# A change to a kernel

A Trainium2 kernel in raw Bass. Each change is traced through the code before it is run; then its result is given, and at the end why.

## The inputs

The reference program's inputs, by name, type and shape:

~~~text
L0_attn_x: float32 [2, 2048, 256]
L0_attn_W_w: float32 [768, 256]
L0_attn_W_b: float32 [768]
L0_attn_proj_w: float32 [256, 256]
L0_attn_proj_b: float32 [256]
L0_attn_ln_g: float32 [256]
L0_attn_ln_b: float32 [256]
L0_attn_rpb: float32 [1023, 16]
L0_ffn_W_Q: float32 [256, 256]
L0_ffn_W_K: float32 [256, 256]
L0_ffn_W_O: float32 [256, 256]
L0_ffn_W_inv: float32 [256, 256]
L0_ffn_V_fwd: float32 [8, 256, 64]
L0_ffn_W_fwd: float32 [8, 256, 64]
L0_ffn_U_fwd: float32 [8, 256, 64]
L0_ffn_b_fwd: float32 [8, 256]
L0_ffn_V_inv: float32 [8, 256, 64]
L0_ffn_W_inv_exp: float32 [8, 256, 64]
L0_ffn_U_inv: float32 [8, 256, 64]
L0_ffn_b_inv: float32 [8, 256]
L0_ffn_router_w1: float32 [256, 256]
L0_ffn_router_b1: float32 [256]
L0_ffn_router_w2: float32 [8, 256]
L0_ffn_router_b2: float32 [8]
L0_ffn_alpha_bi: float32 []
L0_ffn_expert_bias: float32 [8]
L1_attn_log_A: float32 [256, 16]
L1_attn_D_skip: float32 [256]
L1_attn_dt_bias: float32 [256]
L1_attn_W_dt: float32 [256, 256]
L1_attn_b_dt: float32 [256]
L1_attn_W_B: float32 [4096, 256]
L1_attn_b_B: float32 [4096]
L1_attn_W_C: float32 [4096, 256]
L1_attn_b_C: float32 [4096]
L1_ffn_wg1: float32 [256, 64]
L1_ffn_bg1: float32 [64]
L1_ffn_wg2: float32 [64, 40]
L1_ffn_bg2: float32 [40]
L1_ffn_We: float32 [20, 256, 256]
L1_ffn_be: float32 [20, 256]
~~~

## The kernel

This version passes the check below. Parts that the changes do not touch are left out, as marked.

~~~python
from contextlib import ExitStack
import concourse.bass as bass
import concourse.mybir as mybir
ALU = mybir.AluOpType
ACT = mybir.ActivationFunctionType
AX = mybir.AxisListType.X
F32 = mybir.dt.float32
BF16 = mybir.dt.bfloat16
F32R = mybir.dt.float32r
U32 = mybir.dt.uint32
I32 = mybir.dt.int32
P = 128
B, S, D = 2, 2048, 256
NTOK = B * S
KT = D // P
CH = 512
# ... lines 17 to 28 left out
class Steps:
    def __init__(self, eng, sem):
        self.eng, self.sem, self.base, self.n = eng, sem, 0, 0
# ... lines 32 to 35 left out
    def go(self, ins):
        ins.then_inc(self.sem, 1)
        self.n += 1
    def wait(self):
        self.eng.wait_ge(self.sem, self.base + self.n)
# ... lines 41 to 56 left out
    def sem(self, name):
        return self.nc.alloc_semaphore(f"{self.prefix}_{name}")
# ... lines 59 to 109 left out
        for step in range(STEPS):
# ... lines 111 to 141 left out
def phase_attention(nc, t):
    t.rows = [nc.dram_tensor(f"moe_sorted{h}", (GROUP_LIST[h] * P, D), F32).ap() for h in range(len(GROUP_LIST))]
    with nc.cleanup_on_exit(), ExitStack() as ctx:
        sp = Space(nc, ctx, "att")
# ... lines 146 to 161 left out
        hidden = sp.sb("hidden", [P, CH])
# ... lines 163 to 206 left out
        def _(eng):
# ... lines 208 to 267 left out
            eng.dma_start(hidden[:, CH - P:CH], t.squares[:, 2]).then_inc(const_loaded, 16)
# ... lines 269 to 286 left out
            for p in range(PAIRS):
# ... lines 288 to 294 left out
                for h, n in BLANKS[2 * p:2 * p + 2]:
                    eng.dma_start(t.rows[h].rearrange("(n p) d -> p n d", p=P)[:, TPC * n:TPC * (n + 1), :],
                                  hidden[:, 0:D].unsqueeze(1).to_broadcast([P, TPC, D])).then_inc(blank_stored, 16)
# ... lines 298 to 301 left out
        def _(eng):
# ... lines 303 to 309 left out
            def round_stack(p):
                eng.wait_ge(stage_loaded, 192 * (p + 1))
                after(eng, s2_ready, NP2 * (p - 2))
                for n, dst in enumerate((ks, qs)):
                    nc.gpsimd.tensor_copy(dst[p % 3][0:P // 2 + ROWS, :], stage[1 - n][0:P // 2 + ROWS, :]).then_inc(stack_ready, 1)
# ... lines 315 to 343 left out
            def add_bias(u):
                two = t.v_sb[:, 2 * u:2 * u + 2, :]
                eng.wait_ge(v_copied, u + 1)
                nc.gpsimd.tensor_tensor(two, two, t.bv_in.to_broadcast([P, 2, D]), ALU.add).then_inc(v_done, 1)
# ... lines 348 to 519 left out
        def _(eng):
# ... lines 521 to 529 left out
            def copy_out(p):
# ... lines 531 to 533 left out
                nc.scalar.copy(oT[0][:], o_ps[:, 0]).then_inc(oT_ready[0], 1)
# ... lines 535 to 540 left out
            def read_upper(use, u):
# ... lines 542 to 544 left out
                for dst in (t.high_in[:, at].bitcast(F32R), t.low_in[:, at]):
                    ins = nc.scalar.activation(dst, o_ps[:, use % 2], ACT.Identity, bias=t.bqk_in[:, 2 * n + 1:2 * n + 2])
# ... lines 547 to 549 left out
            def read_values(use, u):
                eng.wait_ge(use_ready, use + 1)
                nc.scalar.copy(t.v_sb[:, 2 * u:2 * u + 2, :], o_ps[:, use % 2].rearrange("p (j d) -> p j d", j=2)).then_inc(v_copied, 1)
# ... lines 553 to 575 left out
        def _(eng):
            nc.vector.memset(stage[1][:], 1.0).then_inc(ones_set, 1)
            nc.vector.memset(hidden[:], 0.0).then_inc(ones_set, 1)
# ... lines 579 to 583 left out
            step(nc.vector.tensor_scalar(tab[:, 0, 0:RPB], tab[:, 0, 0:RPB], clamped[:, 0:1], float(HD), ALU.subtract, ALU.mult))
            step(nc.vector.tensor_scalar(tab[:, 1, P:P + RPB], tab[:, 1, P:P + RPB], clamped[:, 0:1], float(HD), ALU.subtract, ALU.mult))
# ... lines 586 to 590 left out
            for u in range(HALVES):
                n = u % 2
                eng.wait_ge(high_ready, u + 1)
                nc.vector.scalar_tensor_tensor(out=t.low_in[:, u % SLOT], in0=s12[:, u % 4], scalar=t.bqk_in[:, 2 * n:2 * n + 1],
                                               in1=t.high_in[:, u % SLOT], op0=ALU.add, op1=ALU.subtract).then_inc(low_ready, 1)
# ... lines 596 to 599 left out
            for n, dst in enumerate((ks, qs)):
                nc.vector.tensor_copy(dst[0][0:P // 2 + ROWS, :], stage[1 - n][0:P // 2 + ROWS, :]).then_inc(stack_ready, 1)
                eng.wait_ge(stack_ready, n + 1)
            def largest(p, x, b):
# ... lines 604 to 610 left out
                else:
                    after(eng, s1_read, HID_FREE[at])
                    nc.vector.tensor_tensor_reduce(out=hid[HID[at]][:, 0:width], in0=piece, in1=hidden[:, CH - width:CH], scale=1.0, scalar=-3.0e38,
                                                   op0=ALU.add, op1=ALU.max, accum_out=most).then_inc(s1_read, 1)
# ... lines 615 to 619 left out
            def negate(p, n):
# ... lines 621 to 623 left out
                nc.vector.tensor_scalar(mxT[n][:], s1[0:2 * HALF, S1_BANK[at], 0:P], -1.0, None, ALU.mult).then_inc(s1_read, 1)
# ... lines 625 to 629 left out
            def normalise(p, b):
# ... lines 631 to 637 left out
                if b == 0:
                    nc.vector.tensor_tensor(out, view[:, :, :, 0:HD], rsum[:].unsqueeze(3).to_broadcast([P, 4, TPC, HD]),
                                            ALU.mult).then_inc(s1_read, 1)
                else:
                    for g in range(4):
                        ins = nc.vector.tensor_tensor(out[:, 3 - g], view[:, g, :, 0:HD],
                                                      rsum[:, g].unsqueeze(2).to_broadcast([P, TPC, HD]), ALU.mult)
# ... lines 645 to 682 left out
def phase_fused(nc, t):
    with nc.cleanup_on_exit(), ExitStack() as ctx:
        sp = Space(nc, ctx, "ffn")
        ident, idb = sp.sb("ident", [P, P]), sp.sb("idb", [P, P], BF16)
        router = sp.sb("router", [P, KT, 2 * NW])
        eps, one = sp.sb("eps", [P, 1]), sp.sb("one", [P, 1])
        place = Region(t.z_sb)
        raw = place(2, KT, CH)
# ... lines 691 to 696 left out
        lgT = raw[:, 1, 1]
# ... lines 698 to 711 left out
        pb, gain, bump = sp.sb("pb", [P, D]), sp.sb("gain", [P, D]), sp.sb("bump", [P, D])
        keep = sp.sb("keep", [P, NCH])
        x = sp.sb("x", [P, TPC, D])
        y = sp.sb("y", [P, TPC, D])
        x1 = sp.sb("x1", [P, TPC, D])
        oT = sp.sb("oT", [P, 2, KT, P])
        stats1 = sp.sb("stats1", [P, TPC, 6])
        mv1 = sp.sb("mv1", [P, 2, TPC, 2])
        std1, rstd1 = sp.sb("std1", [P, 2, TPC]), sp.sb("rstd1", [P, 2, TPC])
        less = sp.sb("less", [P, TPC])
        carry = sp.sb("carry", [P, KT])
        small = sp.sb("small", [P, 2, KT])
        alpha = sp.sb("alpha", [P, 1])
        b2, be = sp.sb("b2", [P, KE]), sp.sb("be", [P, KE])
        alphas = sp.sb("alphas", [NSP * NW, 1])
        pick = sp.sb("pick", [NSP * NW, 3])
        bopart = sp.sb("bopart", [NSP * NW, 3, D], BF16)
        work = sp.psum("work", [P, RING5, CH])
        o_ps = sp.psum("o_ps", [P, 2, CH])
        lg_ps = sp.psum("lg_ps", [P, CH])
        wq, wk, wi, vq, vk, wo, bias, u, wdt = t.folded
        iq, ik, raw0, whole = t.inner_q, t.inner_k, t.first_raw, t.whole
        sel = res[0:NSP * NW].rearrange("p t d -> p (t d)").rearrange("p (g q) -> p g q", g=NG)
        bo, borest, bosum = (ky[0:NSP * NW].rearrange("p k n -> p (k n)")[:, n * D:(n + 1) * D] for n in range(3))
        u_flat, o_flat, dt = t.u_flat, t.o_flat, t.dt_sb
        ident_loaded, inner_loaded, outer_loaded = sp.sem("ident_loaded"), sp.sem("inner_loaded"), sp.sem("outer_loaded")
        const_loaded, small_loaded, pool_set = sp.sem("const_loaded"), sp.sem("small_loaded"), sp.sem("pool_set")
# ... lines 739 to 745 stand in the diff
        act_read, dve_read = sp.sem("act_read"), sp.sem("dve_read")
        lg_ready, exp_ready = sp.sem("lg_ready"), sp.sem("exp_ready")
        shifted = sp.sem("shifted")
        wst_ready, wT_ps_ready, wT_ready = sp.sem("wst_ready"), sp.sem("wT_ps_ready"), sp.sem("wT_ready")
        ky_used = sp.sem("ky_used")
        o_ready, o_read = sp.sem("o_ready"), sp.sem("o_read")
        var_ready, std_ready = sp.sem("var_ready"), sp.sem("std_ready")
        x2_ready = sp.sem("x2_ready")
        x_lo_ready = sp.sem("x_lo_ready")
        abs_ready, expn_ready, corr_ready, log_ready = (sp.sem("abs_ready"), sp.sem("expn_ready"), sp.sem("corr_ready"),
                                                        sp.sem("log_ready"))
        dt_ready = sp.sem("dt_ready")
        idb_ready, dve_step = sp.sem("idb_ready"), sp.sem("dve_step")
        block = ctx.enter_context(nc.Block())
        jobs = []
        for m in range(KT):
            col = slice(m * P, (m + 1) * P)
            for c0, c1 in ((0, CH), (CH, WF)):
                jobs.append((iq[:, m, c0:c1], P, [wi[:, k, col] for k in range(KT)], [vq[:, 1, k, c0:c1] for k in range(KT)], 1.0, None))
            jobs.append((ik[:, m, :], P, [wi[:, k, col] for k in range(KT)], [vk[:, 1, k, :] for k in range(KT)], 1.0, None))
        INNER = len(jobs)
        for br in range(2):
            for m in range(KT):
                col = slice(m * P, (m + 1) * P)
                right = (lambda k: vq[:, 0, k]) if br == 0 else (lambda k: iq[:, k])
                for c0, c1 in ((0, CH), (CH, WF)):
                    jobs.append((None, P, [wq[:, k, col] for k in range(KT)], [right(k)[:, c0:c1] for k in range(KT)], 1.0,
                                 (t.aq_hi[:, br, m, c0:c1], t.aq_lo[:, br, m, c0:c1])))
                right = (lambda k: vk[:, 0, k]) if br == 0 else (lambda k: ik[:, k])
                jobs.append((None, P, [wk[:, k, col] for k in range(KT)], [right(k) for k in range(KT)], 1.0,
                             (t.ak_hi[:, br, m], t.ak_lo[:, br, m])))
            for g in range(GB):
                jobs.append((t.uo[:, br * GB + g], P, [u[:, br, k, g * P:(g + 1) * P] for k in range(KT)],
                             [wo[:, k] for k in range(KT)], alpha[:, 0:1] if br else 1.0, None))
        jobs.append((bo, NSP * NW, [bias[:, k] for k in range(KT)], [wo[:, k] for k in range(KT)], alphas[:, 0:1], None))
        splits = [n for n, j in enumerate(jobs) if j[5]]
        WEIGHED = {4: (0, 1), 5: (2, 3), 6: (4, 5), 7: (6, 7)}
        ORDER = [("hidden", 0), ("to", 0), ("hidden", 1), ("hidden", 2), ("proj", 0), ("to", 1), ("hidden", 3),
                 ("proj", 1), ("v", 0), ("w", 0), ("lgT", 0), ("v", 1), ("w", 1), ("x2T", 0), ("x2T", 1)]
        for g in range(2, NG):
            ORDER += [("v", g), ("w", g)]
            if g == 4:
                ORDER += [("dt", m) for m in range(KT)]
            ORDER += [("weight", n) for n in WEIGHED.get(g, ())]
# ... lines 790 to 796 stand in the diff
        PROLOGUE = [("to", 0), ("job", 0), ("job", 1), ("proj", 0), ("to", 1), ("job", 2), ("proj", 1)]
        PROLOGUE += [("job", n) for n in range(3, 18)] + [("x1T", 0), ("x1T", 1)] + [("job", n) for n in range(18, len(jobs))]
        EPILOGUE = [u for u in ORDER if u[0] in PREVIOUS]
        def reads(uses, who):
            return sum(who is None or READER[u[0]] == who for u in uses)
        def order_of(c):
            if c == BEFORE:
                return PROLOGUE
            if c == BEYOND:
                return EPILOGUE
            return [u for u in ORDER if u[0] not in (PREVIOUS if c == 0 else NEXT if c == LAST else ())]
        def count(c, use, who=None):
            mine = order_of(c)
            upto = reads(mine[:mine.index(use) + 1], who)
            return upto + sum(reads(order_of(n), who) for n in range(BEFORE, c))
        def filled(eng, c, use):
            eng.wait_ge(work_ready, count(c, use))
        def emptied(eng, c, use):
            if READER[use[0]] == "act":
                eng.wait_ge(act_read, count(c, use, "act"))
            else:
                eng.wait_ge(dve_read, count(c, use, "dve"))
        def bank(c, use):
            if c in (BEFORE, BEYOND):
                return order_of(c).index(use) % RING5
            return AT[use] % RING5
        def ps(c, use):
            return work[:, bank(c, use)]
        def bank_free(eng, c, use):
            mine = order_of(c)
            here = [u for u in mine[:mine.index(use)] if bank(c, u) == bank(c, use)]
            if here:
                emptied(eng, c, here[-1])
            elif 0 < c < BEYOND:
                emptied(eng, c - 1, [u for u in order_of(c - 1) if bank(c - 1, u) == bank(c, use)][-1])
# ... lines 832 to 835 left out
        def corr_at(c):
            return prod[:, KT:2 * KT] if c == BEYOND else raw[:, 0] if c == LAST else tokens(c + 1)
# ... lines 838 to 840 left out
        def _(eng):
            eng.dma_start(ident[:], t.ident).then_inc(ident_loaded, 16)
            for dst, src in ((wi, t.winv), (vq[:, 1], t.vq[:, 1]), (vk[:, 1], t.vk[:, 1])):
                eng.dma_start(dst, src).then_inc(inner_loaded, 16)
# ... lines 845 to 847 left out
            def load_res(c):
                eng.wait_ge(x1_ready, c + 1)
# ... lines 850 to 855 left out
            for dst, src in ((wp, t.wproj), (pb, t.bproj), (gain, t.ln_g), (bump, t.ln_b), (keep, t.keep)):
                eng.dma_start(dst[:], src).then_inc(const_loaded, 16)
            for dst, src in ((vk[:, 0], t.vk[:, 0]), (u, t.u)):
                eng.dma_start(dst, src).then_inc(outer_loaded, 16)
# ... lines 860 to 866 left out
        def _(eng):
            step = Steps(eng, pool_set)
            step(nc.gpsimd.memset(eps[:], EPS))
            step(nc.gpsimd.memset(one[:], 1.0))
            step(nc.gpsimd.memset(carry[:], 0.0))
            step(nc.gpsimd.memset(router[:], 0.0))
            eng.wait_ge(const_loaded, 16 * 5)
            def add_biases(p):
                eng.wait_ge(x_loaded, 16 * p + 16)
                after(eng, x1_ready, p)
                nc.gpsimd.tensor_tensor(y[:], x[:], pb[:].unsqueeze(1).to_broadcast([P, TPC, D]), ALU.add).then_inc(biased, 1)
                eng.wait_ge(biased, 2 * p + 1)
                nc.gpsimd.tensor_tensor(x[:], x[:], bump[:].unsqueeze(1).to_broadcast([P, TPC, D]), ALU.add).then_inc(biased, 1)
# ... lines 880 to 882 left out
        def _(eng):
            def exact(out, w_hi, w_lo, x_hi, x_lo, first, last):
                nc.tensor.matmul(out, w_hi, x_hi, start=first, stop=False)
                nc.tensor.matmul(out, w_hi, x_lo, start=False, stop=False)
                return nc.tensor.matmul(out, w_lo, x_hi, start=False, stop=last)
            def turn_o(c, n):
                for j in range(2):
                    at = (TPC * (c + 1) + 2 * n + j) * D
                    for k in range(KT):
                        mm = nc.tensor.transpose(ps(c, ("to", n))[:, (j * KT + k) * P:(j * KT + k + 1) * P], o_flat[:, ds(at + k * P, P)],
                                                 ident[:])
                mm.then_inc(work_ready, 1)
            def project(c, n):
                emptied(eng, c, ("to", n))
                for j in range(2):
                    for k in range(KT):
                        mm = nc.tensor.matmul(ps(c, ("proj", n))[:, j * D:(j + 1) * D], oT[:, j, k], wp[:, k], start=k == 0, stop=k == KT - 1)
                mm.then_inc(work_ready, 1)
            def turn_x1(c, k):
                eng.wait_ge(x1_ready, c + 2)
                for j in range(TPC):
                    mm = nc.tensor.transpose(ps(c, ("x1T", k))[:, j * P:(j + 1) * P], x1[:, j, k * P:(k + 1) * P], ident[:])
                mm.then_inc(work_ready, 1)
            def product(c, use, a_hi, a_lo, br, src, col):
                for k in range(KT):
                    mm = exact(ps(c, use), a_hi[:, br, k, col], a_lo[:, br, k, col], hi[:, src, k], lo[:, src, k], k == 0, k == KT - 1)
                mm.then_inc(work_ready, 1)
            def branch_logits(c):
                emptied(eng, c, ("hidden", 3))
                for q in range(2 * KT):
                    mm = nc.tensor.matmul(ps(c, ("lgT", 0))[32 * q:32 * q + 32], router[:, q % KT], hT[:, q // KT, q % KT],
                                          start=True, stop=True)
                mm.then_inc(work_ready, 1)
            def logits(c):
                emptied(eng, c, ("lgT", 0))
                after(eng, wT_ready, c)
                for j in range(TPC):
                    mm = nc.tensor.matmul(lg_ps[:, j * NW:(j + 1) * NW], lgT[:, j * P:(j + 1) * P], fold[:], start=True, stop=True)
                mm.then_inc(lg_ready, 1)
            def turn_x2(c, k):
                eng.wait_ge(x2_ready, c)
                for j in range(TPC):
                    mm = nc.tensor.transpose(ps(c, ("x2T", k))[:, j * P:(j + 1) * P], res[:, j, k * P:(k + 1) * P], ident[:])
                mm.then_inc(work_ready, 1)
            def step_size(c, m):
                eng.wait_ge(x_lo_ready, KT * c)
                col = slice(m * P, (m + 1) * P)
                for k in range(KT):
                    mm = exact(ps(c, ("dt", m)), t.wdt_hi[:, k, col], t.wdt_lo[:, k, col], x_hi[:, k], x_lo[:, k], k == 0, k == KT - 1)
# ... lines 932 to 940 left out
            def outputs(c):
                for j in range(TPC):
# ... lines 943 to 946 left out
                    for g in range(NG):
                        if j == 0:
                            emptied(eng, c, ("weight", g))
                        mm = nc.tensor.matmul(out_half(j), prod[:, g, tok], t.uo[:, g], start=False, stop=g == NG - 1)
                    mm.then_inc(o_ready, 1)
            def chunk(c):
                eng.wait_ge(lo_ready, 2 * c + 1)
                for use in order_of(c):
# ... lines 955 to 958 left out
                    if kind == "hidden":
                        product(c, use, t.aq_hi, t.aq_lo, g // 2, 0, slice(KR + g % 2 * P, KR + (g % 2 + 1) * P))
                    elif kind == "to":
                        turn_o(c, g)
                    elif kind == "proj":
                        project(c, g)
                    elif kind == "x1T":
                        turn_x1(c, g)
                    elif kind == "lgT":
# ... lines 968 to 972 left out
                    elif kind == "weight":
                        if g == 0:
                            eng.wait_ge(wT_ready, c + 1)
                        nc.tensor.matmul(ps(c, use), t.sel_sb[:, g], wT[:], start=True, stop=True).then_inc(work_ready, 1)
# ... lines 977 to 986 left out
            for use in PROLOGUE:
                kind, n = use
                bank_free(eng, BEFORE, use)
                if kind == "to":
                    turn_o(BEFORE, n)
                elif kind == "proj":
                    eng.wait_ge(const_loaded, 16 * 5)
                    project(BEFORE, n)
                elif kind == "x1T":
                    turn_x1(BEFORE, n)
                else:
# ... lines 998 to 1001 left out
                    if n == INNER + 3 * KT + GB:
                        emptied(eng, BEFORE, ("job", INNER - 1))
                    _, rows, left, right, _, _ = jobs[n]
                    for k in range(KT):
                        mm = nc.tensor.matmul(ps(BEFORE, use)[0:rows, 0:right[0].shape[-1]], left[k], right[k], start=k == 0, stop=k == KT - 1)
                    mm.then_inc(work_ready, 1)
            eng.wait_ge(act_read, reads(PROLOGUE, "act"))
            eng.wait_ge(dve_read, reads(PROLOGUE, "dve"))
# ... lines 1010 to 1013 left out
            emptied(eng, LAST, ("w", NG - 1))
# ... lines 1015 to 1017 left out
                step_size(BEYOND, m)
        @block.scalar
        def _(eng):
            eng.wait_ge(inner_loaded, 16 * 3)
            for dst, src in ((wq, t.wq), (vq[:, 0], t.vq[:, 0]), (wk, t.wk), (wo, t.wo), (bias, t.bffn)):
                eng.dma_start(dst, src).then_inc(outer_loaded, 16)
            eng.wait_ge(pool_set, 4)
            for dst, src in ((alpha[:], t.alpha), (alphas[:], t.alphas), (pick[:], t.pick), (router[:, :, 0:KE], t.w2),
                             (t.routerb[:], t.b1), (b2[:], t.b2), (be[:], t.be), (sel, t.sel), (t.count_sb[:], t.count),
                             (small[:, 0], t.b_dt), (small[:, 1], t.dt_bias), (wdt, t.w_dt)):
                eng.dma_start(dst, src).then_inc(small_loaded, 16)
            def read_o(c, n):
                if n > 0:
                    filled(eng, c, ("proj", n - 1))
                elif not (c == BEFORE):
                    filled(eng, c - 1, ("proj", 1))
                filled(eng, c, ("to", n))
                nc.scalar.copy(oT[:], ps(c, ("to", n)).rearrange("p (j k q) -> p j k q", j=2, k=KT)).then_inc(act_read, 1)
            def deviation1(c, n):
                eng.wait_ge(var1_ready, 2 * (c + 1) + n + 1)
                nc.scalar.activation(std1[:, n], mv1[:, n, :, 1], ACT.Sqrt, bias=eps[:]).then_inc(std1_ready, 1)
            def write_x1(c):
                eng.wait_ge(less_ready, c + 2)
                after(eng, res_loaded, 16 * (c + 1))
                for j in range(TPC):
                    ins = nc.scalar.activation(x1[:, j], y[:, j], ACT.Identity, bias=less[:, j:j + 1], scale=rstd1[:, 1, j:j + 1])
                ins.then_inc(x1_ready, 1)
            def read_x1(c, dst):
# ... lines 1046 to 1055 stand in the diff
                    filled(eng, c, ("w", NG - 1))
                nc.scalar.copy(hi[:, a], src[:, a]).then_inc(hi_ready, 1)
            def hidden(c, n):
                filled(eng, c, ("hidden", n))
                nc.scalar.activation(hT[:, n // 2, n % 2], ps(c, ("hidden", n)), ACT.Gelu,
                                     bias=t.routerb[:, n % 2:n % 2 + 1]).then_inc(act_read, 1)
            def read_logits(c):
                filled(eng, c, ("lgT", 0))
                eng.wait_ge(lo_ready, 2 * c + 2)
                after(eng, lg_ready, c)
                nc.scalar.copy(lgT[:], ps(c, ("lgT", 0))).then_inc(act_read, 1)
            def sums(c, g):
                filled(eng, c, ("w", g))
                after(eng, ky_used, NG * c + g - 1)
                nc.scalar.copy(ky[:, g % 2], ps(c, ("w", g))).then_inc(act_read, 1)
            def turned(c):
                eng.wait_ge(wT_ps_ready, c + 1)
                after(eng, o_ready, TPC * c)
                nc.scalar.copy(wT[:], lg_ps[0:NSP * NW, 0:CH // 2].bitcast(BF16)).then_inc(wT_ready, 1)
            def deviation(c):
                eng.wait_ge(var_ready, c)
                nc.scalar.activation(std[:], mv[:, :, 1], ACT.Sqrt, bias=eps[:]).then_inc(std_ready, 1)
            def read_x2(c):
                for k in range(KT):
                    filled(eng, c, ("x2T", k))
                    nc.scalar.copy(x_hi[:, k], ps(c, ("x2T", k)))
                    nc.scalar.copy(u_flat[:, ds(((c - 1) * KT + k) * CH, CH)], ps(c, ("x2T", k))).then_inc(act_read, 1)
            def add_bias(c):
# ... lines 1084 to 1086 left out
                for m in range(KT):
                    filled(eng, c, ("dt", m))
                    nc.scalar.activation(dt[:, m, ds((c - 1) * CH, CH)], ps(c, ("dt", m)), ACT.Identity,
                                         bias=t.dt_bias_sb[:, m:m + 1]).then_inc(act_read, 1)
# ... lines 1091 to 1093 left out
            def log_of(c):
                eng.wait_ge(corr_ready, c)
                nc.scalar.activation(expn_at(c), expn_at(c), ACT.Ln, bias=one[:]).then_inc(log_ready, 1)
            def chunk(c, first, last):
                for n in range(4):
                    hidden(c, n)
                    if not last and n in (0, 2):
# ... lines 1101 to 1103 left out
                for g in range(NG):
                    sums(c, g)
                    if g == 0:
                        read_logits(c)
                        if not last:
# ... lines 1109 to 1114 left out
                    if g == 3 and not last:
                        deviation1(c, 1)
                    if g == 4:
                        turned(c)
                        if not last:
# ... lines 1120 to 1122 left out
                        if not last:
                            read_x1(c, raw)
# ... lines 1125 to 1128 left out
                if not last:
                    for a in range(2):
                        round_hi(c, raw, a)
            for use in PROLOGUE:
                kind, n = use
                if kind == "to":
                    read_o(BEFORE, n)
                elif kind == "job":
# ... lines 1137 to 1142 left out
                    dst, rows, _, right, scale, parts = jobs[n]
                    filled(eng, BEFORE, use)
                    if parts:
                        s = splits.index(n)
                        after(eng, split, s - 1)
                        dst = whole[:, s % 2, 0:right[0].shape[-1]]
                    nc.scalar.activation(dst, ps(BEFORE, use)[0:rows, 0:right[0].shape[-1]], ACT.Identity, scale=scale).then_inc(act_read, 1)
                elif use == ("x1T", KT - 1):
# ... lines 1151 to 1161 left out
        def _(eng):
            step = Steps(eng, dve_step)
            def residual(c, n):
                eng.wait_ge(biased, 2 * (c + 1) + 1)
                filled(eng, c, ("proj", n))
                two = slice(2 * n, 2 * n + 2)
                nc.vector.tensor_tensor(y[:, two], ps(c, ("proj", n)).rearrange("p (j d) -> p j d", j=2), y[:, two], ALU.add).then_inc(dve_read, 1)
                emptied(eng, c, ("proj", n))
                for j in (2 * n, 2 * n + 1):
                    nc.vector.bn_stats(stats1[:, j], y[:, j])
            def moments(n):
                eng.drain()
                for j in range(TPC):
                    ins = nc.vector.bn_aggr(mv1[:, n, j], stats1[:, j])
                ins.then_inc(var1_ready, 1)
            def centre(c):
                eng.wait_ge(std1_ready, 2 * (c + 1) + 1)
                step(nc.vector.reciprocal(rstd1[:, 0], std1[:, 0]))
                for j in range(TPC):
                    step.go(nc.vector.scalar_tensor_tensor(out=y[:, j], in0=y[:, j], scalar=mv1[:, 0, j, 0:1], in1=gain[:],
                                                           op0=ALU.subtract, op1=ALU.mult))
            def scale(c):
                eng.wait_ge(biased, 2 * (c + 1) + 2)
                step.wait()
                for j in range(TPC):
                    step.go(nc.vector.scalar_tensor_tensor(out=y[:, j], in0=y[:, j], scalar=rstd1[:, 0, j:j + 1], in1=x[:, j],
                                                           op0=ALU.mult, op1=ALU.add))
            def spread(c):
                step.wait()
                eng.sem_inc(xl_used, 1)
                for j in range(TPC):
                    nc.vector.bn_stats(stats1[:, j], y[:, j])
                moments(1)
            def outer_norm(c):
                eng.wait_ge(std1_ready, 2 * (c + 1) + 2)
                step(nc.vector.reciprocal(rstd1[:, 1], std1[:, 1]))
# ... lines 1198 to 1208 stand in the diff
            def round_lo(c, src, a):
                eng.wait_ge(hi_ready, 2 * (c + 1) + a + 1)
                nc.vector.tensor_tensor(lo[:, a], src[:, a], hi[:, a].bitcast(F32), ALU.subtract).then_inc(lo_ready, 1)
            def multiply(c, g):
                emptied(eng, c, ("w", g))
                if g == 0:
                    after(eng, o_ready, TPC * c)
                nc.vector.tensor_tensor(prod[:, g], ps(c, ("v", g)), ky[:, g % 2], ALU.mult).then_inc(dve_read, 1)
                emptied(eng, c, ("v", g))
                eng.sem_inc(ky_used, 1)
            flat = lambda a: a.unsqueeze(2).to_broadcast([P, TPC * 2, KE])
            several = lambda a, n: a.unsqueeze(2).to_broadcast([P, TPC, n, NW])
            def shift(c):
                eng.wait_ge(lg_ready, c + 1)
                step(nc.vector.tensor_tensor(lg[:], lg_ps[:, 0:TPC * NW].rearrange("p (a k) -> p a k", k=KE),
                                             t.logitb[:].unsqueeze(1).to_broadcast([P, TPC * 2, KE]), ALU.add))
                step(nc.vector.tensor_reduce(red[:], lg[:], AX, ALU.max))
                nc.vector.tensor_tensor(lg[:], lg[:], flat(red[:]), ALU.subtract).then_inc(shifted, 1)
            def weights(c):
                eng.wait_ge(exp_ready, c + 1)
                step(nc.vector.tensor_reduce(red[:], lg[:], AX, ALU.add))
                step(nc.vector.tensor_tensor(den[:], red[:].rearrange("p (n b) -> p n b", b=2),
                                             t.count_sb[:, ds(c * TPC, TPC)].unsqueeze(2).to_broadcast([P, TPC, 2]), ALU.mult))
                step(nc.vector.reciprocal(inv[:], den[:].rearrange("p n b -> p (n b)")))
                step(nc.vector.tensor_tensor(wts[:].rearrange("p n (b k) -> p (n b) k", b=2), lg[:], flat(inv[:]), ALU.mult))
                after(eng, wT_ps_ready, c)
                step(nc.vector.tensor_copy(wst[:, :, 0:3], several(wts[:], 3)))
# ... lines 1236 to 1238 left out
            def weigh(c, g):
                filled(eng, c, ("weight", g))
                nc.vector.tensor_tensor(prod[:, g], ps(c, ("weight", g)), prod[:, g], ALU.mult).then_inc(dve_read, 1)
            def means(c):
                eng.wait_ge(res_loaded, 16 * c)
                for n in range(2):
                    eng.wait_ge(o_ready, TPC * (c - 1) + 2 * n + 2)
                    two = slice(2 * n, 2 * n + 2)
                    nc.vector.tensor_tensor(res[:, two], o_ps[:, n].rearrange("p (j d) -> p j d", j=2), res[:, two], ALU.add).then_inc(o_read, 1)
# ... lines 1248 to 1254 left out
            def normalise(c):
                eng.wait_ge(std_ready, c)
                step(nc.vector.reciprocal(rstd[:], std[:]))
                for j in range(TPC):
                    ins = nc.vector.tensor_scalar(res[:, j], res[:, j], mv[:, j, 0:1], rstd[:, j:j + 1], ALU.subtract, ALU.mult)
                ins.then_inc(x2_ready, 1)
                eng.wait_ge(x2_ready, c)
            def round_x2(c):
                for k in range(KT):
                    emptied(eng, c, ("x2T", k))
                    nc.vector.tensor_tensor(x_lo[:, k], u_flat[:, ds(((c - 1) * KT + k) * CH, CH)], x_hi[:, k].bitcast(F32),
                                            ALU.subtract).then_inc(x_lo_ready, 1)
            def minus_abs(c):
                emptied(eng, c, ("dt", KT - 1))
                pre = tokens(c - 1)
                nc.vector.scalar_tensor_tensor(out=expn_at(c), in0=pre, scalar=-1.0, in1=pre, op0=ALU.mult, op1=ALU.min).then_inc(abs_ready, 1)
            def correction(c):
                expn, corr = expn_at(c), corr_at(c)
                eng.wait_ge(expn_ready, c)
                step(nc.vector.tensor_scalar(corr, expn, 1.0, 1.0, ALU.add, ALU.subtract))
                nc.vector.tensor_tensor(corr, expn, corr, ALU.subtract).then_inc(corr_ready, 1)
                eng.wait_ge(corr_ready, c)
                step(nc.vector.scalar_tensor_tensor(out=corr, in0=tokens(c - 1), scalar=0.0, in1=corr, op0=ALU.max, op1=ALU.add))
            def softplus(c):
                eng.wait_ge(log_ready, c)
                nc.vector.tensor_tensor(tokens(c - 1), corr_at(c), expn_at(c), ALU.add).then_inc(dt_ready, 1)
                eng.wait_ge(dt_ready, c)
            def chunk(c, first, last):
                if not first:
                    means(c)
                if not last:
                    residual(c, 0)
                if not first:
                    normalise(c)
                if not last:
                    residual(c, 1)
                    moments(0)
                for g in range(NG):
                    multiply(c, g)
                    for n in WEIGHED.get(g, ()):
                        weigh(c, n)
                    if g == 0 and not last:
                        centre(c)
                    if g == 1:
                        shift(c)
                        if not last:
                            scale(c)
                    if g == 2:
                        if not first:
                            round_x2(c)
                        weights(c)
                        if not last:
                            spread(c)
                    if g == 3 and not last:
                        outer_norm(c)
                    if g == 4 and not first:
                        minus_abs(c)
                    if g == 5 and not first:
# ... lines 1313 to 1321 stand in the diff
            for b in range(2):
                nc.vector.tensor_tensor(fold[:, b * KE:(b + 1) * KE], ident[:, 64 * b:64 * b + KE], ident[:, 64 * b + 32:64 * b + 32 + KE],
                                        ALU.add).then_inc(idb_ready, 1)
            eng.wait_ge(pool_set, 4)
            eng.wait_ge(const_loaded, 16 * 5)
            for use in PROLOGUE:
                kind, n = use
                if kind == "proj":
                    residual(BEFORE, n)
                    if n == 1:
                        moments(0)
                        centre(BEFORE)
                        scale(BEFORE)
                        spread(BEFORE)
                elif kind == "job":
                    if n == INNER + 6:
                        outer_norm(BEFORE)
                    if jobs[n][5]:
                        s, (hi_part, lo_part) = splits.index(n), jobs[n][5]
                        src = whole[:, s % 2, 0:hi_part.shape[-1]]
                        emptied(eng, BEFORE, use)
                        step(nc.vector.tensor_copy(hi_part, src))
                        nc.vector.tensor_tensor(lo_part, src, hi_part.bitcast(F32), ALU.subtract).then_inc(split, 1)
                elif use == ("x1T", KT - 1):
                    running_sum(BEFORE, raw0)
            for a in range(2):
                round_lo(BEFORE, raw0, a)
            eng.wait_ge(small_loaded, 16 * 12)
            step(nc.vector.tensor_tensor(t.logitb[:], b2[:], be[:], ALU.add))
            step(nc.vector.tensor_copy(t.sel_sb[:], sel))
            step(nc.vector.tensor_tensor(t.dt_bias_sb[:], small[:, 0], small[:, 1], ALU.add))
            step(nc.vector.tensor_copy(t.wdt_hi[:], wdt))
            step(nc.vector.tensor_tensor(t.wdt_lo[:], wdt, t.wdt_hi[:].bitcast(F32), ALU.subtract))
            emptied(eng, BEFORE, ("job", len(jobs) - 1))
# ... lines 1356 to 1359 left out
            step(nc.vector.tensor_scalar(bosum, bopart[:, 0], pick[:, 0:1], None, ALU.mult))
            step(nc.vector.scalar_tensor_tensor(out=bosum, in0=bopart[:, 1], scalar=pick[:, 1:2], in1=bosum, op0=ALU.mult, op1=ALU.add))
            nc.vector.scalar_tensor_tensor(out=t.bo_stack[:], in0=bopart[:, 2], scalar=pick[:, 2:3], in1=bosum,
                                           op0=ALU.mult, op1=ALU.add).then_inc(folded_ready, 1)
# ... lines 1364 to 1373 left out
def phase_scan(nc, t):
    with nc.cleanup_on_exit(), ExitStack() as ctx:
        sp = Space(nc, ctx, "ssm")
# ... lines 1377 to 1382 left out
        raw = sp.sb("raw", [P, 2, KT, 2 * P])
# ... lines 1384 to 1412 left out
        def _(eng):
            for dst, src in ((skip[:], t.d_skip), (par[:, 0], t.log_a), (par[:, 3], t.b_b), (par[:, 4], t.b_c)):
                eng.dma_start(dst, src).then_inc(small_loaded, 16)
            for m in range(KT):
                eng.dma_start(raw[:, m], t.w_bc[0, m]).then_inc(raw_loaded[m], 16)
            with eng.Fori(0, N - 1) as n:
                for m in range(KT):
                    eng.wait_ge(w_ready, KT * n + m + 1)
                    eng.dma_start(raw[:, m], t.w_bc[ds(n + 1, 1), m].rearrange("a p k c -> (a p) k c")).then_inc(raw_loaded[m], 16)
        @block.tensor
        def _(eng):
            def exact(out, w_hi, w_lo, k, tok, first, last):
                nc.tensor.matmul(out, w_hi, hi[:, k, tok], start=first, stop=False)
                nc.tensor.matmul(out, w_hi, lo[:, k, tok], start=False, stop=False)
                return nc.tensor.matmul(out, w_lo, hi[:, k, tok], start=False, stop=last)
            eng.sem_inc(b_read, B_RING)
            eng.sem_inc(c_read, C_RING)
            with eng.Fori(0, N) as n:
                for m in range(KT):
                    eng.wait_ge(w_ready, KT * n + m + 1)
                    for ch in range(NCH):
# ... lines 1434 to 1437 left out
                        for ps, ring, read, ready, col in ((b_ps, B_RING, b_read, b_ready, slice(0, P)),
                                                           (c_ps, C_RING, c_read, c_ready, slice(P, 2 * P))):
                            eng.wait_ge(read, unit + 1)
                            for k in range(KT):
                                mm = exact(ps[:, i % ring], w_hi[m][:, k, col], w_lo[m][:, k, col], k, chunk(ch), k == 0, k == KT - 1)
                            mm.then_inc(ready, 1)
        @block.scalar
        def _(eng):
            eng.sem_inc(h_ready, A_RING)
            eng.sem_inc(y_added, Y_RING)
            def parameters(n, m):
                nc.scalar.copy(cur[:, m].unsqueeze(2), par[:, :, m, ds(n, 1)]).then_inc(cur_ready, 1)
                eng.wait_ge(raw_loaded[m], 16 * n + 16)
                nc.scalar.copy(w_hi[m][:], raw[:, m]).then_inc(w_hi_ready, 1)
                eng.wait_ge(cur_ready, KT * n + m + 1)
            def round_hi(ch):
                nc.scalar.copy(hi[:, :, chunk(ch)], u[:, ch]).then_inc(hi_ready, 1)
# ... lines 1455 to 1464 left out
            def states(n, first, last):
                for i in range(UNITS):
# ... lines 1467 to 1481 left out
                    if i == NCH and not last:
# ... lines 1483 to 1497 left out
        def _(eng):
            eng.sem_inc(multiplied, H_RING)
            def multiply(n, i):
# ... lines 1501 to 1504 left out
                nc.gpsimd.tensor_tensor(at, at, h[:, i % H_RING], ALU.mult).then_inc(multiplied, 1)
            def states(n, first, last):
                for i in range(UNITS):
# ... lines 1508 to 1510 left out
                    elif not last:
# ... lines 1512 to 1517 left out
                    nc.gpsimd.tensor_tensor(part, part, cc[:, i % Y_RING], ALU.add).then_inc(y_added, 1)
# ... lines 1519 to 1524 left out
        def _(eng):
            def round_w(n, m):
                eng.wait_ge(w_hi_ready, KT * n + m + 1)
                eng.wait_ge(cur_ready, KT * n + m + 1)
                nc.vector.tensor_tensor(w_lo[m][:], raw[:, m], w_hi[m][:].bitcast(F32), ALU.subtract).then_inc(w_ready, 1)
# ... lines 1530 to 1533 left out
            def driven(n, i):
                m, unit = i // NCH, UNITS * n + i
                eng.wait_ge(b_ready, unit + 1)
                nc.vector.scalar_tensor_tensor(out=inp[:, i % 2], in0=b_ps[:, i % B_RING], scalar=cur[:, m, 3:4],
                                               in1=u[:, i % NCH, m], op0=ALU.add, op1=ALU.mult).then_inc(b_read, 1)
            def decayed(n, i):
# ... lines 1540 to 1542 left out
                nc.vector.scalar_tensor_tensor(out=inp[:, i % 2], in0=a_ps[:, i % A_RING], scalar=1.0, in1=inp[:, i % 2],
                                               op0=ALU.subtract, op1=ALU.mult).then_inc(inp_ready, 1)
            def scan(n, i):
# ... lines 1546 to 1548 left out
                nc.vector.tensor_tensor_scan(h[:, i % H_RING], a_ps[:, i % A_RING], inp[:, i % 2],
                                             0.0 if first else h[:, (i - 1) % H_RING, CH - 1:CH],
                                             ALU.mult, ALU.add).then_inc(h_ready, 1)
            def states(n, first, last):
                for i in range(UNITS):
# ... lines 1554 to 1556 left out
                    elif not last:
# ... lines 1558 to 1563 left out
                    elif not last:
# ... lines 1565 to 1567 left out
                    if i == NCH + 1 and not last:
                        round_w(n + 1, 0)
            eng.wait_ge(small_loaded, 64)
            nc.vector.tensor_scalar(skip[:], skip[:], 1.0, None, ALU.add).then_inc(skip_ready, 1)
            eng.wait_ge(par_ready, 1)
            nc.vector.tensor_scalar(par[:, 1], par[:, 1], -1.0, None, ALU.mult).then_inc(negated, 1)
# ... lines 1574 to 1576 left out
            nc.vector.tensor_tensor(par[:, 4], par[:, 4], par[:, 2], ALU.mult).then_inc(par_ready, 1)
# ... lines 1578 to 1605 left out
def phase_mixture(nc, t):
# ... lines 1607 to 1610 left out
    with nc.cleanup_on_exit(), ExitStack() as ctx:
        sp = Space(nc, ctx, "moe")
        ident = sp.sb("ident", [P, P])
        hidden = sp.sb("hidden", [P, P])
# ... lines 1615 to 1640 left out
        upto, before = sp.sb("upto", [P, E2]), sp.sb("before", [P, E2])
# ... lines 1642 to 1698 left out
        def _(eng):
            eng.dma_start(ident[:], t.ident).then_inc(ident_loaded, 16)
            for dst, src in ((g1, t.g1), (b1, t.g1b), (g2, t.g2), (b2, t.g2b), (iota, t.iota), (hidden, t.squares[:, 2]),
                             (be, t.bmoe), (pick, t.pick20)):
                eng.dma_start(dst[:], src).then_inc(const_loaded, 16)
# ... lines 1704 to 1755 left out
        def _(eng):
# ... lines 1757 to 1792 left out
            def count(h):
# ... lines 1794 to 1798 left out
                for n in range(tiles):
                    mm = nc.tensor.matmul(total[:, n + 1:], all_ones[:], both[:, n:n + 1, :].to_broadcast([P, tiles - n, E2]),
# ... lines 1801 to 1882 left out
        def _(eng):
            eng.wait_ge(pool_set, 1)
            def copy_z(c):
                for at in (2 * c, 2 * c + 1):
                    eng.wait_ge(z_ready, at + 1)
                    nc.scalar.copy(x3[:, 2 * at:2 * at + 2], z_ps[:, at % 2].rearrange("p (j d) -> p j d", j=2)).then_inc(z_copied, 1)
# ... lines 1889 to 1892 left out
            def copy_x(c):
                eng.wait_ge(xT_ready[0], c + 1)
                after(eng, rt_ready, c - 1)
                nc.scalar.copy(xT[c % 2][:, 0], xT_ps[:, 0]).then_inc(xT_read[0], 1)
# ... lines 1897 to 1906 left out
            def read_rows(p):
                eng.wait_ge(turned, p + 1)
                after(eng, y_ready, p - 2)
                nc.scalar.copy(rowsT[p % 3][:].rearrange("p j k n -> p (j k n)"), z_ps[:, p % 2]).then_inc(rowsT_ready, 1)
            def read_y(p):
                eng.wait_ge(y_ready, p + 1)
                after(eng, mixed_stored[p % 4], 16 * (p // 4))
                nc.scalar.copy(mixed[p % 4][:].rearrange("p j d -> p (j d)"), y_ps[:, p % 2]).then_inc(y_read_act, 1)
# ... lines 1915 to 1981 left out
        def _(eng):
# ... lines 1983 to 1989 left out
            def prepare():
# ... lines 1991 to 1996 left out
                step(nc.vector.tensor_scalar(be[:], bepart[:, 0], pick[:, 0:1], None, ALU.mult))
                step(nc.vector.scalar_tensor_tensor(out=be[:], in0=bepart[:, 1], scalar=pick[:, 1:2], in1=be[:], op0=ALU.mult, op1=ALU.add))
                nc.vector.scalar_tensor_tensor(out=be_stack[:], in0=bepart[:, 2], scalar=pick[:, 2:3], in1=be[:],
                                               op0=ALU.mult, op1=ALU.add).then_inc(be_ready, 1)
            def over(x, tiles):
                return x.unsqueeze(2).to_broadcast([P, tiles, E2])
            def along(x, tiles):
                return x.unsqueeze(1).to_broadcast([P, tiles, E2])
# ... lines 2005 to 2013 left out
            def normalise(c):
# ... lines 2015 to 2017 left out
                for n in range(TPC * c, TPC * (c + 1)):
                    ins = nc.vector.tensor_scalar(x3[:, n], x3[:, n], mv[:, n, 0:1], rstd[:, n:n + 1], ALU.subtract, ALU.mult)
# ... lines 2020 to 2024 left out
            def choose(h):
# ... lines 2026 to 2028 left out
                step(nc.vector.tensor_tensor(p, lg_ps[:, 0:tiles * E2].rearrange("p (n e) -> p n e", e=E2), along(b2[:], tiles), ALU.add))
# ... lines 2030 to 2032 left out
                step(nc.vector.tensor_reduce(red[:, 0:tiles], p, AX, ALU.add))
                step(nc.vector.reciprocal(inv[:, 0:tiles], red[:, 0:tiles]))
                nc.vector.tensor_tensor(p, p, over(inv[:, 0:tiles], tiles), ALU.mult)
# ... lines 2036 to 2043 left out
                for k in range(2):
                    step.go(nc.vector.tensor_tensor(mine[:, k, 0:tiles], along(iota[:], tiles), over(topf[:, 0:tiles, k], tiles), ALU.is_equal))
                step.wait()
                nc.vector.tensor_tensor(both[:, 0:tiles], mine[:, 0, 0:tiles], mine[:, 1, 0:tiles], ALU.add).then_inc(both_ready, 1)
            def settle(h):
# ... lines 2049 to 2051 left out
                step(nc.vector.tensor_scalar(number[:], total[:, tiles], float(P - 1), None, ALU.add))
                step(nc.vector.tensor_scalar(number[:], number[:], 7, None, ALU.logical_shift_right))
                step(nc.vector.tensor_copy(rounds[:], number[:]))
                step(nc.vector.tensor_tensor_scan(upto[:], ones20[:], rounds[:], 0.0, ALU.mult, ALU.add))
                step(nc.vector.tensor_tensor(before[:], upto[:], rounds[:], ALU.subtract))
                step(nc.vector.tensor_scalar(before[:], before[:], float(P), None, ALU.mult))
                nc.vector.tensor_tensor(spot[:, 0:tiles], total[:, 0:tiles], along(before[:], tiles), ALU.add).then_inc(spot_read, 1)
                eng.wait_ge(spot_read, h + 1)
                for k in range(2):
                    step.go(nc.vector.tensor_tensor(picked[:, k, 0:tiles], mine[:, k, 0:tiles], spot[:, 0:tiles], ALU.mult))
                step.wait()
                step(nc.vector.tensor_reduce(place_f[:, :, 0:tiles], picked[:, :, 0:tiles], AX, ALU.add))
                nc.vector.tensor_copy(place[h][:], place_f[:, :, 0:tiles]).then_inc(place_ready, 1)
            def list_tiles(h):
                length = GROUP_LIST[h]
                step(nc.vector.tensor_tensor(passed[:, 0:length], order_f[:, 0:length].unsqueeze(2).to_broadcast([P, length, E2]),
                                             upto[:].unsqueeze(1).to_broadcast([P, length, E2]), ALU.is_ge))
                step(nc.vector.tensor_reduce(expert[:, 0:length], passed[:, 0:length], AX, ALU.add))
                nc.vector.tensor_scalar(cols[h][:], expert[:, 0:length], float(E2 - 1), float(D), ALU.min, ALU.mult).then_inc(cols_ready, 1)
# ... lines 2071 to 2075 left out
            def combine(at):
                q, j = divmod(at, TPC)
                eng.wait_ge(back_loaded[at % 6], 32 * (at // 6 + 1))
                for k in range(2):
                    ins = nc.vector.scalar_tensor_tensor(out=x3[:, at], in0=back[at % 6][:, k], scalar=top[:, at, k:k + 1],
                                                         in1=x3[:, at], op0=ALU.mult, op1=ALU.add)
# ... lines 2082 to 2091 left out
            def finish(q):
# ... lines 2093 to 2095 left out
                for j in range(TPC):
                    ins = nc.vector.tensor_scalar(out[q % 2][:, j], x3[:, TPC * q + j], mv2[:, q % 2, j, 0:1], rstd2[:, q % 2, j:j + 1],
                                                  ALU.subtract, ALU.mult)
# ... lines 2099 to 2106 left out
            nc.vector.tensor_scalar(earlier[:], hidden[:], -1.0, None, ALU.is_lt).then_inc(dve_set, 1)
# ... lines 2108 to 2148 left out
def host_layout(v):
# ... lines 2150 to 2169 left out
    hidden = np.where(np.arange(P)[None, :] > np.arange(P)[:, None], f(-1e30), f(0))
    a["squares"] = np.stack([eye, eye[::-1], hidden, hidden.T], axis=1)
# ... lines 2172 to 2218 left out
    sp = Space(nc, ctx, "fus")
# ... lines 2220 to 2231 left out
def declare(nc, arrays):
    def array(name):
        a = arrays[name]
        return nc.dram_tensor(f"in_{name}", a.shape, mybir.dt.from_np(a.dtype), kind="ExternalInput").ap()
# ... lines 2236 to 2284 left out
def program(nc, t):
# ... lines 2286 to 2289 left out
    t.x1T = nc.dram_tensor("x1T", (P, KT, NTOK), F32).ap()
# ... lines 2291 to 2318 left out
~~~

## The check

Each version is built for the chip and then run in the instruction-level simulator with its race detector on. The run must end, and the outputs must be finite and agree with the reference within bounds. A version can fail by a data race, a semaphore race, a deadlock, NaN or inf, wrong values, a read of memory that it has not written, or a refusal by the build. The simulator fills memory that was never written with NaN and refuses most reads of bytes that still belong to an earlier tile.

## Change 1, to the kernel above

~~~diff
--- before.py
+++ after.py
@@ -739,7 +739,7 @@
         split, folded_ready = sp.sem("split"), sp.sem("folded_ready")
         x_loaded, biased, xl_used = sp.sem("x_loaded"), sp.sem("biased"), sp.sem("xl_used")
         var1_ready, std1_ready, less_ready = sp.sem("var1_ready"), sp.sem("std1_ready"), sp.sem("less_ready")
-        x1_ready, cum_ready = sp.sem("x1_ready"), sp.sem("cum_ready")
+        x1_ready, x1_copied, cum_ready = sp.sem("x1_ready"), sp.sem("x1_copied"), sp.sem("cum_ready")
         res_loaded = sp.sem("res_loaded")
         hi_ready, lo_ready = sp.sem("hi_ready"), sp.sem("lo_ready")
         work_ready = sp.sem("work_ready")
@@ -790,7 +790,7 @@
             if g == 4:
                 ORDER += [("x1T", k) for k in range(KT)]
         AT = {use: n for n, use in enumerate(ORDER)}
-        READER = {"job": "act", "to": "act", "proj": "dve", "x1T": "act", "hidden": "act", "lgT": "act", "v": "dve", "w": "act",
+        READER = {"job": "act", "to": "act", "proj": "dve", "x1T": "dve", "hidden": "act", "lgT": "act", "v": "dve", "w": "act",
                   "x2T": "act", "dt": "act", "weight": "dve"}
         PREVIOUS, NEXT = ("x2T", "dt"), ("to", "proj", "x1T")
         BEFORE, LAST, BEYOND = -1, NCH - 1, NCH
@@ -1046,10 +1046,10 @@
                 after(eng, lo_ready, 2 * (c + 1))
                 for k in range(KT):
                     filled(eng, c, ("x1T", k))
-                    nc.scalar.copy(dst[:, 0, k], ps(c, ("x1T", k))).then_inc(act_read, 1)
+                    nc.scalar.copy(dst[:, 0, k], ps(c, ("x1T", k))).then_inc(x1_copied, 1)
             def round_hi(c, src, a):
                 if a == 0:
-                    emptied(eng, c, ("x1T", KT - 1))
+                    eng.wait_ge(x1_copied, KT * (c + 2))
                 else:
                     eng.wait_ge(cum_ready, c + 2)
                 if c != BEFORE:
@@ -1198,11 +1198,11 @@
                 nc.vector.scalar_tensor_tensor(out=less[:], in0=mv1[:, 1, :, 0], scalar=-1.0, in1=rstd1[:, 1],
                                                op0=ALU.mult, op1=ALU.mult).then_inc(less_ready, 1)
             def running_sum(c, of):
+                for k in range(KT):
+                    eng.wait_ge(x1_copied, KT * (c + 1) + k + 1)
+                    nc.vector.tensor_tensor_scan(of[:, 1, k], one[:].to_broadcast([P, CH]), ps(c, ("x1T", k)), carry[:, k:k + 1],
+                                                 ALU.mult, ALU.add).then_inc(dve_read, 1)
                 emptied(eng, c, ("x1T", KT - 1))
-                for k in range(KT):
-                    step.go(nc.vector.tensor_tensor_scan(of[:, 1, k], one[:].to_broadcast([P, CH]), of[:, 0, k], carry[:, k:k + 1],
-                                                         ALU.mult, ALU.add))
-                step.wait()
                 nc.vector.tensor_scalar(carry[:].unsqueeze(2), of[:, 1, :, CH - 1:CH], keep[:, ds(c + 1, 1)], None,
                                         ALU.mult).then_inc(cum_ready, 1)
                 eng.wait_ge(cum_ready, c + 2)
@@ -1313,9 +1313,10 @@
                         correction(c)
                     if g == 6 and not first:
                         softplus(c)
+                    if g == 6 and not last:
+                        running_sum(c, raw)
                 if not last:
                     round_lo(c, raw, 0)
-                    running_sum(c, raw)
                     round_lo(c, raw, 1)
             eng.wait_ge(ident_loaded, 16)
             nc.vector.tensor_copy(idb[:], ident[:]).then_inc(idb_ready, 1)
~~~

### Trace

**Step 1. Hunks, in order.**
- 739: adds semaphore `x1_copied`.
- 790: `READER["x1T"]` goes from "act" to "dve". Every `count(..., "act")` and `count(..., "dve")` past an x1T use changes, so every wait on `act_read` and `dve_read` does too.
- 1046, `read_x1`: the ACT copy from `ps(c, ("x1T", k))` into `dst[:, 0, k]` increments `x1_copied`. `round_hi` with a == 0 waits for `x1_copied >= KT * (c + 2)`.
- 1198, `running_sum`: the scan reads the PSUM bank instead of `of[:, 0, k]`. Each scan waits on `x1_copied` and increments `dve_read`. The `step.go` and `step.wait` pair goes, and `emptied(x1T, KT-1)` now follows the scans.
- 1313: `running_sum(c, raw)` moves from after `round_lo(c, raw, 0)` to g == 6 inside the g loop, behind `softplus`.

**Step 2. Values of x1_copied.** KT = 2. In the prologue c = -1, so ACT makes 2 increments. `running_sum(BEFORE)` waits for KT * 0 + k + 1 = 1, then 2. For c = 0 it waits for 3, then 4. `round_hi(-1, ..., 0)` waits for 2 and `round_hi(0, ..., 0)` for 4. The sole incrementer is the ACT copy, in k order. These values fit.

**Step 3. Can the ACT copy and the DVE scan meet in one PSUM bank?** The Trainium skill's PSUM page says that two engines on the same bank and quadrant collide, even when both only read. The scan of k waits for `KT * (c + 1) + k + 1`, an increment attached to the copy of that same k. ACT is then reading at most k + 1, which is another bank of `work`. That line closes the collision.

**Step 4. Operands of the scan.** There is one PSUM tensor (the x1T bank, fp32), one SBUF broadcast (`one`) and one SBUF pointer scalar (`carry`). A VectorE instruction may take one tensor input from PSUM, so this is legal. The output `of[:, 1, k]` is in SBUF. The waits that went with the removed `step.wait()` guarded `of[:, 1]` before `carry` is rewritten. `emptied(eng, c, ("x1T", KT - 1))` now takes that role, provided the DVE's own increments have the ordinal that `count` gives them.

**Step 5. Do they in the prologue?** The "dve" uses of PROLOGUE are now proj 0, proj 1, x1T 0 and x1T 1. `count(-1, ("x1T", 1), "dve")` = 4. DVE increments twice in `residual` and twice in the scans, so it reaches 4. The jobs are "act" uses. The wait closes, and `eng.wait_ge(dve_read, reads(PROLOGUE, "dve"))` on PE is also for 4.

**Step 6. The early write of raw[:, 1] in a chunk.** `lgT = raw[:, 1, 1]`, and the scan with k = 1 now writes it at g == 6. The last reader of `lgT` is `logits` on PE. `shift(c)` at g == 1 waits for `lg_ready >= c + 1` on the same DVE queue, before g == 6. That orders the write behind the read.

**Step 7. Does the DVE order of a chunk match ORDER?** The scheme rests on one cumulative count, so the reads must occur in the sequence of ORDER. The keys of `WEIGHED` end at 7 and its weights cover 0 to 7, so NG = 8. ORDER from g = 4 on is:
- v4, w4, dt0, dt1, weight0, weight1, x1T0, x1T1
- v5, w5, weight2, weight3
- v6, w6, weight4, weight5
- v7, w7, weight6, weight7

The DVE, after the change, runs:
- g = 4: multiply 4, weigh 0, weigh 1
- g = 5: multiply 5, weigh 2, weigh 3
- g = 6: multiply 6, weigh 4, weigh 5, then the scans of x1T0 and x1T1

So the x1T reads come after v5, weight2, weight3, v6, weight4 and weight5, while `count` places them before v5.

**Step 8. Does anything on DVE wait by that count in between?** `multiply` does: `nc.vector.tensor_tensor(prod[:, g], ...).then_inc(dve_read, 1)`, then `emptied(eng, c, ("v", g))`, which is `eng.wait_ge(dve_read, count(c, use, "dve"))`. For c = 0, g = 5:
- Needed: 4 from the prologue, plus the dve uses of `order_of(0)` through v5. Those are proj0, proj1, v0, v1, v2, v3, v4, weight0, weight1, x1T0, x1T1 and v5, which make 12. The wait is for 16.
- Produced: 4 + 2 (`residual`) + 5 (v0 to v4) + 2 (weigh 0, 1) + 1 (v5) = 14.

The missing two increments are those counted for the scans in `running_sum(0, raw)`, later on this same in-order queue. The DVE waits for its own future instructions.

**Step 9. Check of the counting on the kernel before the change.** With x1T an "act" use, the prologue gives 2 and chunk 0 through v5 gives 10, so the wait is for 12. DVE has then made 2 + 2 + 5 + 2 + 1 = 12. The balance is exact, so no left-out incrementer of `dve_read` fills the gap. `order_of(0)` removes only `PREVIOUS` ("x2T", "dt"), so x1T does count at c = 0.

**Step 10. Is g = 5 of chunk 0 reached?** v4's wait needs 4 + 7 = 11, and DVE has 4 + 2 + 5 = 11 there. weight0 and weight1 raise it to 13, then v5 makes 14. On PE, x1T0 and x1T1 have AT 25 and 26. If RING5 is 5 (its value is left out; `work` shares eight banks with `o_ps` and `lg_ps`), they reuse the banks of w4 and w2, since dt is absent at c = 0. Both are act reads made earlier. v5's bank was held by v3. Nothing printed stops sooner.

**Step 11. Early release of the x1T0 bank.** `emptied(0, x1T0)` is `dve_read >= 14`, and v5's increment meets it, so PE may refill that bank (weight3, AT 30) before the scan. That would give the scan wrong data, but the scan is never issued. ACT's copy of x1T0 comes ahead of its w5 copy, on which multiply 5 depends, if `read_x1` stands at its place in ORDER; those ACT lines are partly left out. The fault stays masked by the stop.

**Step 12. Weighing.** The bank release of step 11 is a secondary fault. The self-wait of step 8 is independent of timing: 14 against 16 in the first chunk on every schedule, after which PE and ACT run dry behind the DVE. The forecast is a deadlock at `emptied(eng, 0, ("v", 5))` on the Vector queue.

Verdict before the run: it deadlocks (chance of passing: 3 in 100).

### Result

The version deadlocked.

~~~text
DeadlockException: Deadlock detected!
simulate(): machine quiescent with 40 timeline(s) still parked — deadlock:
  core 0 I-18896: parked on SemWait { wait: SyncWait { sync_type: semaphore, id: 120, ant_name: Some("ffn_work_ready"), wait_mode: sem_ge_imm, wait_value: Some(83), wait_reg: None }, receive_overhead_ns: 0 }
  core 0 I-18951: parked on SemWait { wait: SyncWait { sync_type: semaphore, id: 108, ant_name: Some("ffn_x_loaded"), wait_mode: sem_ge_imm, wait_value: Some(64), wait_reg: None }, receive_overhead_ns: 8 }
  core 0 I-19267: parked on SemWait { wait: SyncWait { sync_type: semaphore, id: 122, ant_name: Some("ffn_dve_read"), wait_mode: sem_ge_imm, wait_value: Some(15), wait_reg: None }, receive_overhead_ns: 29 }
~~~

## Trying a fix

Step 8 found it. `ffn_dve_read` 15 is the count of chunk 0's `("x1T", 1)`, likely PE's `bank_free` before v6; the Vector wait for 16 is among the messages cut. The others follow. `ORDER` must place x1T where DVE scans, and ACT's copy must follow.

~~~diff
--- before.py
+++ after.py
@@ -788,5 +788,5 @@
                 ORDER += [("dt", m) for m in range(KT)]
             ORDER += [("weight", n) for n in WEIGHED.get(g, ())]
-            if g == 4:
+            if g == 6:
                 ORDER += [("x1T", k) for k in range(KT)]
         AT = {use: n for n, use in enumerate(ORDER)}
@@ -1121,6 +1121,4 @@
                         if not first:
                             add_bias(c)
-                        if not last:
-                            read_x1(c, raw)
                     if not first and g == 5:
                         expn_of(c)
@@ -1128,4 +1126,5 @@
                         log_of(c)
                 if not last:
+                    read_x1(c, raw)
                     for a in range(2):
                         round_hi(c, raw, a)
~~~

x1T now follows weight5 in `ORDER`, as on DVE: v5 waits for 14, and x1T1 for 21, both produced. The ACT copies after `sums(c, 7)`, which needs only reads DVE makes before its scans, so no cycle appears. The scans stay behind `softplus`, whose scratch likely shares `raw`. The risk is a left-out ACT line around the removed call, or a PE line tied to the old place. Chance of passing: 83 in 100.

The patched version passed the check.

The pass confirms the new place of x1T in `ORDER` together with the later ACT copy; neither hunk was tested alone, and the patched version was not run on a chip. It cures the fault. ACT's copy now waits behind `sums(c, 7)`, though behind `sums(c, 6)` might do, if left-out lines allow. That the scratch of `softplus` "likely shares `raw`" was a guess: `expn_at` is left out.

## Why change 1 failed

The deciding rule comes from the code: `count` takes its targets from `ORDER`, so one cumulative semaphore is sound only if the engine reads in that sequence. Before the change x1T belonged to ACT, whose copies were counted in `act_read`, so the late scans did not enter the Vector engine's count. The Trainium skill's page on debugging hangs lists unsatisfiable semaphore waits as a cause, and a chip would therefore hang too.

The trace in hindsight. The forecast was right. Step 8 decided it, and step 9 confirmed it. One sentence of step 3 is false: ACT is not held at copy k + 1 while the scan of k runs, for no printed ACT wait stops it there, and it may be past both copies. What keeps ACT off the bank is that its copy of k is complete, and that PE refills the bank only after the wait on `dve_read`. In a chunk of change 1 that wait can pass before the scan, but with five banks the refills are weight3 and v6, which the Vector engine reads and ACT does not. The forecast does not rest on that sentence. Step 1 is too broad where it says that every wait on `act_read` and `dve_read` changes: waits whose count ends before the x1T uses of the prologue keep their targets.

Step 10 guessed `RING5` as 5, its value being left out; the printed wait for 15 fits that guess. Step 11 rested partly on left-out ACT lines.

The second fault, weight3 refilling the bank of x1T0 once v5 raises `dve_read` to 14, stayed masked by the stop. The patched version does not have it: in chunk 0 the count of x1T0 is now 20, and the first scan itself makes that increment.

To carry over. When a change hands a buffer's reads to another engine under one cumulative semaphore, replay that engine's increments in program order against the order table. For a wait on that same engine, compare the target with what has been issued before it. For a wait on another engine, check also that the target cannot be reached before the read that it stands for.
